# Expert pair slots rescheduled over the sixteen steps, expert weights loaded in four groups, and two tensor-engine waits relaxed

A Trainium2 kernel in raw Bass, reviewed for correctness before it was run.

## The reference

~~~python
import numpy as np
import jax
import jax.numpy as jnp
def _softmax(x, axis=-1):
    return jax.nn.softmax(x, axis=axis)
def _gelu(x):
    return jax.nn.gelu(x, approximate=True)
def _silu(x):
    return jax.nn.silu(x)
def _sigmoid(x):
    return jax.nn.sigmoid(x)
def _layernorm(x, axis=-1, eps=1e-05):
    m = jnp.mean(x, axis=axis, keepdims=True)
    v = jnp.var(x, axis=axis, keepdims=True)
    return (x - m) / jnp.sqrt(v + eps)
def _scatter_add(tgt, idx, src, axis=0):
    return tgt.at[idx].add(src)
def _segment_sum(src, seg, n):
    return jax.ops.segment_sum(src, seg, n)
kernel_name = 'mk_prb_d1_jaxref_r8_040e68'
def setup_inputs(seed: int=0):
    np.random.seed(seed)
    _w = jnp.asarray
    def _L0_attn_setup():
        import jax, jax.numpy as jnp
        import numpy as np
        from jax import lax
        B, L, H = (2, 128, 256)
        E, N, TR, K = (512, 16, 128, 4)
        key = jax.random.key(seed)
        ks = jax.random.split(key, 10)
        s = lambda d: 1.0 / np.sqrt(d)
        return {'input_states': jax.random.normal(ks[0], (B, L, H), jnp.float32), 'W_in': jax.random.normal(ks[1], (H, 2 * E), jnp.float32) * s(H), 'conv_kernel': jax.random.normal(ks[2], (E, 1, K), jnp.float32) * s(K), 'conv_bias': jax.random.normal(ks[3], (E,), jnp.float32) * 0.01, 'W_x': jax.random.normal(ks[4], (E, TR + 2 * N), jnp.float32) * s(E), 'W_dt': jax.random.normal(ks[5], (TR, E), jnp.float32) * s(TR), 'b_dt': jax.random.normal(ks[6], (E,), jnp.float32) * 0.01, 'W_out': jax.random.normal(ks[7], (E, H), jnp.float32) * s(E), 'A_log': jax.random.uniform(ks[8], (E, N), jnp.float32, 0.0, 2.0), 'D': jax.random.normal(ks[9], (E,), jnp.float32)}
    _L0_attn_in = _L0_attn_setup()
    def _L0_ffn_setup():
        import jax, jax.numpy as jnp
        import numpy as np
        B, S, H, E, K, I = (2, 128, 256, 32, 8, 96)
        key = jax.random.key(seed)
        ks = jax.random.split(key, 5)
        scaled = lambda k, shp, fan: jax.random.normal(k, shp, jnp.float32) * fan ** (-0.5)
        return {'hidden_states': jax.random.normal(ks[0], (B, S, H), jnp.float32), 'router_w': scaled(ks[1], (E, H), H), 'w_gate': scaled(ks[2], (E, H, I), H), 'w_up': scaled(ks[3], (E, H, I), H), 'w_down': scaled(ks[4], (E, I, H), I)}
    _L0_ffn_in = _L0_ffn_setup()
    _d = {'L0_attn_input_states': _L0_attn_in['input_states'], 'L0_attn_W_in': _L0_attn_in['W_in'], 'L0_attn_conv_kernel': _L0_attn_in['conv_kernel'], 'L0_attn_conv_bias': _L0_attn_in['conv_bias'], 'L0_attn_W_x': _L0_attn_in['W_x'], 'L0_attn_W_dt': _L0_attn_in['W_dt'], 'L0_attn_b_dt': _L0_attn_in['b_dt'], 'L0_attn_W_out': _L0_attn_in['W_out'], 'L0_attn_A_log': _L0_attn_in['A_log'], 'L0_attn_D': _L0_attn_in['D'], 'L0_ffn_router_w': _L0_ffn_in['router_w'], 'L0_ffn_w_gate': _L0_ffn_in['w_gate'], 'L0_ffn_w_up': _L0_ffn_in['w_up'], 'L0_ffn_w_down': _L0_ffn_in['w_down']}
    _x0 = _d['L0_attn_input_states']
    _d['L0_attn_input_states'] = jax.random.normal(jax.random.fold_in(jax.random.key(seed), 1), (16, 256, 256), dtype=_x0.dtype)
    del _x0
    return _d
def reference(L0_attn_input_states, L0_attn_W_in, L0_attn_conv_kernel, L0_attn_conv_bias, L0_attn_W_x, L0_attn_W_dt, L0_attn_b_dt, L0_attn_W_out, L0_attn_A_log, L0_attn_D, L0_ffn_router_w, L0_ffn_w_gate, L0_ffn_w_up, L0_ffn_w_down):
    def _L0_attn_ref(input_states, W_in, conv_kernel, conv_bias, W_x, W_dt, b_dt, W_out, A_log, D):
        import jax, jax.numpy as jnp
        import numpy as np
        from jax import lax
        B, L, H = (2, 128, 256)
        E, N, TR, K = (512, 16, 128, 4)
        b, l, _ = input_states.shape
        dtype = input_states.dtype
        proj = jnp.einsum('blh,he->bel', input_states, W_in)
        hidden, gate = jnp.split(proj, 2, axis=1)
        x = lax.conv_general_dilated(hidden, conv_kernel, window_strides=(1,), padding=((K - 1, K - 1),), feature_group_count=E)[..., :l]
        hidden = jax.nn.silu(x + conv_bias[None, :, None])
        hs_ble = hidden.transpose(0, 2, 1)
        ssm_p = jnp.einsum('ble,ed->bld', hs_ble, W_x)
        dt, Bm, Cm = jnp.split(ssm_p, [TR, TR + N], axis=-1)
        dts = jax.nn.softplus(jnp.einsum('blr,re->ble', dt, W_dt) + b_dt)
        A = -jnp.exp(A_log.astype(jnp.float32))
        dA = jnp.exp(dts[..., None] * A[None, None])
        dBu = dts[..., None] * Bm[:, :, None, :] * hs_ble[..., None]
        def step(state, inp):
            a, bu, c = inp
            state = a * state + bu
            y = jnp.einsum('ben,bn->be', state.astype(dtype), c)
            return (state, y)
        init = jnp.zeros((b, E, N), dtype=dtype)
        _, ys = lax.scan(step, init, (dA.transpose(1, 0, 2, 3), dBu.transpose(1, 0, 2, 3), Cm.transpose(1, 0, 2)))
        scan_out = ys.transpose(1, 2, 0)
        y = (scan_out + hidden * D[None, :, None]) * jax.nn.silu(gate)
        return jnp.einsum('bel,eh->blh', y, W_out)
    def _L0_ffn_ref(hidden_states, router_w, w_gate, w_up, w_down):
        import jax, jax.numpy as jnp
        import numpy as np
        B, S, H, E, K, I = (2, 128, 256, 32, 8, 96)
        Bq, Sq, Hd = hidden_states.shape
        x = hidden_states.reshape(-1, Hd)
        logits = x @ router_w.T
        probs = jax.nn.softmax(logits.astype(jnp.float32), axis=-1)
        rw, sel = jax.lax.top_k(probs, K)
        rw = rw / jnp.sum(rw, axis=-1, keepdims=True)
        rw = rw.astype(x.dtype)
        def body(acc, operand):
            e, wg, wu, wd = operand
            w_e = jnp.sum(jnp.where(sel == e, rw, jnp.zeros_like(rw)), axis=-1)
            h = jax.nn.silu(x @ wg) * (x @ wu)
            return (acc + h @ wd * w_e[:, None], None)
        acc0 = jnp.zeros_like(x)
        acc, _ = jax.lax.scan(body, acc0, (jnp.arange(E), w_gate, w_up, w_down))
        return acc.reshape(Bq, Sq, Hd)
    x = L0_attn_input_states
    xn = _layernorm(x, axis=-1)
    x = x + _L0_attn_ref(xn, L0_attn_W_in, L0_attn_conv_kernel, L0_attn_conv_bias, L0_attn_W_x, L0_attn_W_dt, L0_attn_b_dt, L0_attn_W_out, L0_attn_A_log, L0_attn_D) + _L0_ffn_ref(xn, L0_ffn_router_w, L0_ffn_w_gate, L0_ffn_w_up, L0_ffn_w_down)
    return x
_drawn_inputs = setup_inputs
def setup_inputs(seed=0):
    import zlib
    import numpy as np
    out = dict(_drawn_inputs(seed))
    spreads = {}
    factors = {'L0_attn_conv_bias': 8.0, 'L0_attn_b_dt': 22.201}
    for name, (base, spread) in spreads.items():
        noise = np.random.default_rng([zlib.crc32(name.encode()), seed]).standard_normal(out[name].shape)
        drawn = base * np.exp(spread * noise) if base else spread * noise
        out[name] = jnp.asarray(drawn.astype(out[name].dtype))
    for name, factor in factors.items():
        out[name] = (out[name] * factor).astype(out[name].dtype)
    return out
~~~

## The kernel before

This version passed the check below.

~~~python
from contextlib import ExitStack
import concourse.bass as bass
from concourse import mybir
F32 = mybir.dt.float32
ALU = mybir.AluOpType
ACT = mybir.ActivationFunctionType
AX_X = mybir.AxisListType.X
P = 128
def build(nc, x_d, w_in_d, conv_k_d, conv_b_d, w_x_d, w_dt_d, b_dt_d, w_out_d, a_log_d, d_d,
          router_d, w_gate_d, w_up_d, w_down_d, out_d):
    BLOCKS, T, H = x_d.shape
    E, NS = a_log_d.shape
    TAPS = conv_k_d.shape[2]
    R = w_dt_d.shape[0]
    X, _, U = w_gate_d.shape
    TT, HT, ET = T // P, H // P, E // P
    UT = X * U // P
    PAIRS = UT // 2
    TOPK = 8
    assert (TT, HT, ET, R, NS) == (2, 2, 4, P, 16) and BLOCKS % 2 == 0 and UT == 24
    PAIR_AT = [s for s in range(NS) if s % 4 != 1]
    assert len(PAIR_AT) == PAIRS
    FRONT = ["xnT", "logits", "hid0", "hid1", "gate0", "gate1", "weightsT", "low", "C", "dt0", "dt1"]
    READER = {"logits": "V", "gate0": "V", "gate1": "V"}
    NA = sum(READER.get(k, "A") == "A" for k in FRONT)
    NV = len(FRONT) - NA
    FRONT_AT = {s + 1: k for s, k in enumerate(FRONT)}
    GROUP = 3
    GROUPS = PAIRS // GROUP
    BCH = 4
    PIECES = []
    for e in range(4):
        for t in range(3):
            lo, hi = max(e * U, t * P), min((e + 1) * U, (t + 1) * P)
            if lo < hi:
                PIECES.append((t, lo - t * P, hi - t * P, e))
    TRI = 2 * GROUP // 3
    with ExitStack() as ctx:
        def sb(name, shape):
            return ctx.enter_context(nc.sbuf_tensor(name, shape, F32))
        def pb(name, shape):
            return ctx.enter_context(nc.psum_tensor(name, shape, F32))
        def sem(name):
            return ctx.enter_context(nc.semaphore(name))
        w_gate = sb("w_gate", [P, HT, UT * P])
        w_up = sb("w_up", [P, HT, UT * P])
        w_down = sb("w_down", [P, UT, H])
        w_in = sb("w_in", [P, HT, 2 * E])
        w_x = sb("w_x", [P, ET, R + 2 * NS])
        w_dt = sb("w_dt", [P, E])
        w_out = sb("w_out", [P, ET, H])
        router = sb("router", [P, HT, X])
        router_rows = sb("router_rows", [X, H])
        ident = sb("ident", [P, P])
        neg_a = sb("neg_a", [P, ET, NS])
        conv_k = sb("conv_k", [P, ET, TAPS])
        conv_b = sb("conv_b", [P, ET])
        b_dt = sb("b_dt", [P, ET])
        d_half = sb("d_half", [P, ET])
        x_in = sb("x_in", [P, TT, H])
        stats = sb("stats", [P, TT, 6])
        moments = sb("moments", [P, TT, 2])
        var_eps = sb("var_eps", [P, TT])
        minus_half = sb("minus_half", [P, TT])
        eps = sb("eps", [P, TT])
        rstd = sb("rstd", [P, TT])
        xn = sb("xn", [P, TT, H])
        xnT = sb("xnT", [P, 2, HT, T])
        lmax = sb("lmax", [P, TT])
        logit = sb("logit", [P, TT, X])
        expl = sb("expl", [P, TT, X])
        top = sb("top", [P, TT, TOPK])
        rest = sb("rest", [P, TT, X])
        topsum = sb("topsum", [P, TT])
        inv = sb("inv", [P, TT])
        rw = sb("rw", [P, TT, X])
        rwT = sb("rwT", [X, T])
        hp = sb("hp", [P, ET, T + TAPS - 1])
        conv = sb("conv", [P, ET, T])
        tmp = sb("tmp", [P, ET, T])
        u2 = sb("u2", [P, 2, ET, T])
        gate2 = sb("gate2", [P, 2, ET, T])
        dt = sb("dt", [P, 2, ET, T])
        du2 = sb("du2", [P, 2, ET, T])
        low = sb("low", [P, T])
        bcT = sb("bcT", [2 * NS, T])
        c_tok = sb("c_tok", [P, 2, TT, 2 * NS])
        b_rep = sb("b_rep", [P, NS, T])
        rw_rep = sb("rw_rep", [P, 2, 2 * GROUP, T])
        decay = sb("decay", [P, 2, ET, T])
        state = sb("state", [P, 2, ET, T])
        acc = sb("acc", [P, TT, E])
        moe = sb("moe", [P, 3, 2, T])
        res = sb("res", [P, TT, H])
        pair_ps = pb("pair_ps", [P, 2, 2, 2, T])
        turn_ps = pb("turn_ps", [P, TT, E])
        out_ps = pb("out_ps", [P, TT, H])
        front_ps = pb("front_ps", [P, 2, T])
        rw_dram = nc.dram_tensor("rw_dram", [2, X, T], F32).ap()
        b_dram = nc.dram_tensor("b_dram", [2, NS, T], F32).ap()
        w_small_loaded = sem("w_small_loaded")
        w_front_loaded = sem("w_front_loaded")
        w_pair_loaded = sem("w_pair_loaded")
        w_late_loaded = sem("w_late_loaded")
        zeroed = sem("zeroed")
        started = sem("started")
        ident_ready = sem("ident_ready")
        router_turned = sem("router_turned")
        router_ready = sem("router_ready")
        a_exp = sem("a_exp")
        a_ready = sem("a_ready")
        x_loaded = sem("x_loaded")
        stats_ready = sem("stats_ready")
        moments_ready = sem("moments_ready")
        var_ready = sem("var_ready")
        rstd_ready = sem("rstd_ready")
        xn_ready = sem("xn_ready")
        front_filled = sem("front_filled")
        front_read_a = sem("front_read_a")
        front_read_v = sem("front_read_v")
        lmax_ready = sem("lmax_ready")
        expl_ready = sem("expl_ready")
        top_ready = sem("top_ready")
        rw_step = sem("rw_step")
        rw_ready = sem("rw_ready")
        rw_stored = sem("rw_stored")
        b_stored = sem("b_stored")
        gate_tanh = sem("gate_tanh")
        gate_ready = sem("gate_ready")
        conv_step = sem("conv_step")
        conv_tanh = sem("conv_tanh")
        u2_ready = sem("u2_ready")
        z_ready = sem("z_ready")
        nabs_ready = sem("nabs_ready")
        soft_step = sem("soft_step")
        dt_ready = sem("dt_ready")
        du_ready = sem("du_ready")
        b_loaded = [sem(f"b_loaded{c}") for c in range(NS // BCH)]
        rw_loaded = [sem(f"rw_loaded{g}") for g in range(2)]
        decay_ready = sem("decay_ready")
        b_ready = sem("b_ready")
        scanned = sem("scanned")
        turned = sem("turned")
        added = sem("added")
        pair_filled = sem("pair_filled")
        pair_tanh = sem("pair_tanh")
        pair_mul = sem("pair_mul")
        pair_ready = sem("pair_ready")
        pair_used = sem("pair_used")
        y_turned = sem("y_turned")
        y_step = sem("y_step")
        y_ready = sem("y_ready")
        out_filled = sem("out_filled")
        res_loaded = sem("res_loaded")
        res_ready = sem("res_ready")
        stored = sem("stored")
        def wait_alone(eng, signal, value):
            if not isinstance(value, int):
                eng.wait_ge(started, 1)
            eng.wait_ge(signal, value)
        def act_reads(k):
            return sum(READER.get(f, "A") == "A" for f in FRONT[:k])
        def blocks(eng, body):
            body(0, 0, True, False)
            with eng.Fori(0, (BLOCKS - 2) // 2) as g:
                body(2 * g + 1, 1, False, False)
                body(2 * g + 2, 0, False, False)
            body(BLOCKS - 1, 1, False, True)
        block = ctx.enter_context(nc.Block())
        @block.sync
        def _(sp):
            def tokens(dram, i):
                return dram[i, :, :] if isinstance(i, int) else dram[bass.ds(i, 1), :, :].rearrange("o t h -> (o t) h")
            def load_x(i):
                sp.dma_start(x_in[:, :, :], tokens(x_d, i).rearrange("(c p) h -> p c h", p=P)).then_inc(x_loaded, 16)
            def load_res(i):
                sp.dma_start(res[:, :, :], tokens(x_d, i).rearrange("(c p) h -> p c h", p=P)).then_inc(res_loaded, 16)
            def load_rw(i, q, group):
                for t, lo, hi, e in PIECES:
                    dst = rw_rep[lo:hi, group % 2, t::3, :]
                    first = group * TRI * 4 + e
                    src = rw_dram[q, first:first + 4 * (TRI - 1) + 1:4, :]
                    sp.dma_start(dst, src[None, :, :].broadcast_to([hi - lo, TRI, T])).then_inc(rw_loaded[group % 2], 16)
            def load_b(q, c):
                src = b_dram[q, c * BCH:(c + 1) * BCH, :]
                sp.dma_start(b_rep[:, c * BCH:(c + 1) * BCH, :], src[None, :, :].broadcast_to([P, BCH, T])).then_inc(b_loaded[c], 16)
            load_x(0)
            sp.dma_start(router_rows[:, :], router_d).then_inc(w_small_loaded, 16)
            sp.dma_start(neg_a[:, :, :], a_log_d.rearrange("(c p) n -> p c n", p=P)).then_inc(w_small_loaded, 16)
            sp.dma_start(conv_k[:, :, :], conv_k_d.rearrange("(c p) o k -> p c (o k)", p=P)).then_inc(w_small_loaded, 16)
            for dst, src in ((conv_b, conv_b_d), (b_dt, b_dt_d), (d_half, d_d)):
                sp.dma_start(dst[:, :], src.rearrange("(c p) -> p c", p=P), allow_slow_non_contiguous=True).then_inc(w_small_loaded, 16)
            sp.dma_start(w_in[:, :, :], w_in_d.rearrange("(k p) e -> p k e", p=P)).then_inc(w_front_loaded, 16)
            sp.dma_start(w_x[:, :, :], w_x_d.rearrange("(k p) e -> p k e", p=P)).then_inc(w_front_loaded, 16)
            sp.dma_start(w_dt[:, :], w_dt_d).then_inc(w_front_loaded, 16)
            for k in range(HT):
                for dst, src in ((w_gate, w_gate_d), (w_up, w_up_d)):
                    sp.dma_start(dst[:, k, :].rearrange("p (e i) -> p e i", e=X),
                                 src[:, k * P:(k + 1) * P, :].rearrange("e p i -> p e i")).then_inc(w_pair_loaded, 16)
            sp.dma_start(w_down[:, :, :], w_down_d.rearrange("e i h -> (e i) h").rearrange("(j p) h -> p j h", p=P)).then_inc(w_late_loaded, 16)
            sp.dma_start(w_out[:, :, :], w_out_d.rearrange("(k p) h -> p k h", p=P)).then_inc(w_late_loaded, 16)
            sp.wait_ge(xn_ready, 1)
            load_x(1)
            sp.wait_ge(rw_stored, 16)
            load_rw(0, 0, 0)
            load_rw(0, 0, 1)
            sp.wait_ge(b_stored, 16)
            for c in range(NS // BCH):
                load_b(0, c)
            def store(i):
                wait_alone(sp, res_ready, i + 1)
                sp.dma_start(tokens(out_d, i).rearrange("(c p) h -> p c h", p=P), res[:, :, :]).then_inc(stored, 16)
            def residual(i, first):
                if not first:
                    wait_alone(sp, stored, i * 16)
                load_res(i)
            def main(i, q, first, last, ahead):
                if ahead:
                    sp.wait_ge(x_loaded, (i + 2) * 16)
                    sp.wait_ge(xn_ready, i + 2)
                    load_x(i + 2)
                if not first:
                    store(i - 1)
                    residual(i, False)
                else:
                    residual(0, True)
                for group in (2, 3):
                    sp.wait_ge(pair_ready, i * PAIRS + (group - 1) * GROUP)
                    load_rw(i, q, group)
                if last:
                    return
                wait_alone(sp, rw_stored, (i + 2) * 16)
                sp.wait_ge(pair_ready, i * PAIRS + 3 * GROUP)
                load_rw(i + 1, 1 - q, 0)
                wait_alone(sp, b_stored, (i + 2) * 16)
                for c in range(NS // BCH):
                    sp.wait_ge(b_ready, i * NS + (c + 1) * BCH)
                    load_b(1 - q, c)
                sp.wait_ge(pair_ready, (i + 1) * PAIRS)
                load_rw(i + 1, 1 - q, 1)
            main(0, 0, True, False, True)
            with sp.Fori(0, (BLOCKS - 2) // 2 - 1) as g:
                main(2 * g + 1, 1, False, False, True)
                main(2 * g + 2, 0, False, False, True)
            main(BLOCKS - 3, 1, False, False, True)
            main(BLOCKS - 2, 0, False, False, False)
            main(BLOCKS - 1, 1, False, True, False)
            store(BLOCKS - 1)
            sp.wait_ge(stored, BLOCKS * 16)
            sp.wait_ge(rw_stored, BLOCKS * 16)
            sp.wait_ge(b_stored, BLOCKS * 16)
        @block.gpsimd
        def _(pool):
            pool.memset(minus_half[:, :], -0.5).then_inc(started, 1)
            pool.memset(eps[:, :], 1e-5).then_inc(started, 1)
            pool.memset(ident[:, :], 0.0).then_inc(zeroed, 1)
            pool.memset(hp[:, :, 0:TAPS - 1], 0.0).then_inc(zeroed, 1)
            pool.memset(decay[:, :, :, 0:1], 0.0).then_inc(zeroed, 1)
            pool.wait_ge(zeroed, 1)
            pool.affine_select(out=ident[:, :], in_=ident[:, :], compare_op=ALU.not_equal, fill=1.0, base=0,
                               pattern=[[-1, P]], channel_multiplier=1).then_inc(ident_ready, 1)
            def norm(i):
                pool.wait_ge(started, 2)
                pool.wait_ge(moments_ready, i + 1)
                pool.tensor_tensor(var_eps[:, :], moments[:, :, 1], eps[:, :], ALU.add).then_inc(var_ready, 1)
                pool.wait_ge(var_ready, i + 1)
                pool.tensor_tensor(rstd[:, :], var_eps[:, :], minus_half[:, :], ALU.pow).then_inc(rstd_ready, 1)
            def step_input(i, q):
                pool.wait_ge(dt_ready, i + 1)
                pool.tensor_tensor(du2[:, q, :, :], u2[:, q, :, :], dt[:, q, :, :], ALU.mult).then_inc(du_ready, 1)
            def state_input(i, q, n, m):
                if n == 0:
                    pool.wait_ge(du_ready, i + 1)
                if n % BCH == 0:
                    pool.wait_ge(b_loaded[n // BCH], (i + 1) * 16)
                if not (isinstance(i, int) and i == 0 and n < 2):
                    pool.wait_ge(turned, i * NS + n - 1)
                pool.tensor_tensor(state[:, m, :, :], du2[:, q, :, :],
                                   b_rep[:, n, :][:, None, :].broadcast_to([P, ET, T]), ALU.mult).then_inc(b_ready, 1)
            def weigh(i, p):
                if p % GROUP == 0:
                    group = p // GROUP
                    pool.wait_ge(rw_loaded[group % 2], (i * (GROUPS // 2) + group // 2 + 1) * 16 * len(PIECES))
                pool.wait_ge(pair_mul, i * PAIRS + p + 1)
                k = 2 * (p % GROUP)
                pool.tensor_tensor(moe[:, p % 3, :, :], moe[:, p % 3, :, :],
                                   rw_rep[:, (p // GROUP) % 2, k:k + 2, :], ALU.mult).then_inc(pair_ready, 1)
            norm(0)
            step_input(0, 0)
            state_input(0, 0, 0, 0)
            def main(i, q, first, last):
                for s in range(NS):
                    if s < NS - 1:
                        state_input(i, q, s + 1, (s + 1) % 2)
                    elif not last:
                        state_input(i + 1, 1 - q, 0, 0)
                    if s in PAIR_AT:
                        weigh(i, PAIR_AT.index(s))
                    if not last and s == 0:
                        norm(i + 1)
                    if not last and s == 13:
                        step_input(i + 1, 1 - q)
            blocks(pool, main)
        @block.scalar
        def _(act):
            act.wait_ge(w_small_loaded, 6 * 16)
            act.activation(neg_a[:, :, :], neg_a[:, :, :], ACT.Exp).then_inc(a_exp, 1)
            act.wait_ge(router_turned, 1)
            act.activation(router[:, :, :], front_ps[:, 0, 0:HT * X].rearrange("p (k e) -> p k e", k=HT), ACT.Copy).then_inc(router_ready, 1)
            def decays(i, q, n, m):
                if n == 0:
                    act.wait_ge(dt_ready, i + 1)
                if isinstance(i, int) and i == 0 and n < 2:
                    act.wait_ge(zeroed, 3)
                else:
                    act.wait_ge(scanned, i * NS + n - 1)
                for e in range(ET):
                    last = act.activation(decay[:, m, e, 1:T], dt[:, q, e, 1:T], ACT.Exp, scale=neg_a[:, e, n:n + 1])
                last.then_inc(decay_ready, 1)
            def pair(i, p):
                act.wait_ge(pair_filled, i * PAIRS + p + 1)
                if not (isinstance(i, int) and i == 0 and p < 3):
                    act.wait_ge(pair_used, i * PAIRS + p - 2)
                act.activation(moe[:, p % 3, :, :], pair_ps[:, p % 2, 0, :, :], ACT.Tanh, scale=0.5).then_inc(pair_tanh, 1)
            def front(k, i, q):
                name = FRONT[k]
                act.wait_ge(front_filled, i * len(FRONT) + k + 1)
                if name == "xnT":
                    act.activation(xnT[:, q, :, :], front_ps[:, :, :], ACT.Copy).then_inc(front_read_a, 1)
                elif name in ("hid0", "hid1"):
                    e = 2 * (name == "hid1")
                    if name == "hid0":
                        act.wait_ge(zeroed, 3)
                    if not (isinstance(i, int) and i == 0):
                        act.wait_ge(conv_step, i * 3)
                    act.activation(hp[:, e:e + 2, TAPS - 1:], front_ps[:, :, :], ACT.Copy).then_inc(front_read_a, 1)
                elif name in ("gate0", "gate1"):
                    e = 2 * (name == "gate1")
                    act.activation(gate2[:, q, e:e + 2, :], front_ps[:, :, :], ACT.Tanh, scale=0.5).then_inc(gate_tanh, 1)
                elif name == "weightsT":
                    if not (isinstance(i, int) and i == 0):
                        act.wait_ge(rw_stored, i * 16)
                    act.activation(rwT[:, :], front_ps[0:X, 0, :], ACT.Copy).then_inc(front_read_a, 1)
                    act.wait_ge(front_read_a, i * NA + act_reads(k) + 1)
                    act.dma_start(rw_dram[q, :, :], rwT[:, :]).then_inc(rw_stored, 16)
                elif name == "low":
                    if not (isinstance(i, int) and i == 0):
                        act.wait_ge(b_stored, i * 16)
                    act.activation(bcT[:, :], front_ps[0:2 * NS, 1, :], ACT.Copy, scale=0.5)
                    act.activation(low[:, :], front_ps[:, 0, :], ACT.Copy, scale=0.5).then_inc(front_read_a, 1)
                    act.wait_ge(front_read_a, i * NA + act_reads(k) + 1)
                    act.dma_start(b_dram[q, :, :], bcT[0:NS, :]).then_inc(b_stored, 16)
                elif name == "C":
                    act.activation(c_tok[:, q, :, :], front_ps[:, 0, 0:TT * 2 * NS].rearrange("p (t n) -> p t n", t=TT),
                                   ACT.Copy, scale=0.5).then_inc(front_read_a, 1)
                elif name in ("dt0", "dt1"):
                    e = 2 * (name == "dt1")
                    for j in range(2):
                        last = act.activation(conv[:, e + j, :], front_ps[:, j, :], ACT.Identity, bias=b_dt[:, e + j:e + j + 1])
                    last.then_inc(front_read_a, 1)
            def router_exp(i):
                act.wait_ge(lmax_ready, i * 2 + 2)
                act.activation(expl[:, :, :], logit[:, :, :], ACT.Exp).then_inc(expl_ready, 1)
            def conv_first(i):
                act.wait_ge(front_read_a, i * NA + act_reads(FRONT.index("hid1")) + 1)
                if not (isinstance(i, int) and i == 0):
                    act.wait_ge(dt_ready, i)
                for e in range(ET):
                    last = act.activation(conv[:, e, :], hp[:, e, 0:T], ACT.Identity, bias=conv_b[:, e:e + 1], scale=conv_k[:, e, 0:1])
                last.then_inc(z_ready, 1)
            def conv_silu(i):
                act.wait_ge(conv_step, i * 3 + 3)
                act.activation(tmp[:, :, :], conv[:, :, :], ACT.Tanh, scale=0.5).then_inc(conv_tanh, 1)
            def softplus(i):
                act.wait_ge(nabs_ready, i + 1)
                act.activation(tmp[:, :, :], tmp[:, :, :], ACT.Exp).then_inc(soft_step, 1)
                act.wait_ge(soft_step, 2 * i + 1)
                act.activation(tmp[:, :, :], tmp[:, :, :], ACT.Ln, bias=1.0).then_inc(soft_step, 1)
            def front_at(s, i, q):
                if s in FRONT_AT:
                    front(s - 1, i, q)
                if s == 3:
                    router_exp(i)
                if s == 4:
                    conv_first(i)
                if s == 6:
                    conv_silu(i)
                if s == 12:
                    softplus(i)
            for s in range(NS):
                front_at(s, 0, 0)
            decays(0, 0, 0, 0)
            def main(i, q, first, last):
                for s in range(NS):
                    if s < NS - 1:
                        decays(i, q, s + 1, (s + 1) % 2)
                    elif not last:
                        decays(i + 1, 1 - q, 0, 0)
                    if s in PAIR_AT:
                        pair(i, PAIR_AT.index(s))
                    if not last:
                        front_at(s, i + 1, 1 - q)
            blocks(act, main)
        @block.vector
        def _(dve):
            dve.wait_ge(a_exp, 1)
            dve.tensor_scalar(neg_a[:, :, :], neg_a[:, :, :], -1.0, None, ALU.mult).then_inc(a_ready, 1)
            dve.tensor_scalar(d_half[:, :], d_half[:, :], 0.5, None, ALU.mult).then_inc(a_ready, 1)
            def norm(i):
                dve.wait_ge(x_loaded, (i + 1) * 16)
                for c in range(TT):
                    last = dve.bn_stats(stats[:, c, :], x_in[:, c, :])
                last.then_inc(stats_ready, 1)
                wait_alone(dve, stats_ready, i + 1)
                for c in range(TT):
                    last = dve.bn_aggr(moments[:, c, :], stats[:, c, :])
                last.then_inc(moments_ready, 1)
            def normed(i):
                dve.wait_ge(rstd_ready, i + 1)
                if not (isinstance(i, int) and i == 0):
                    dve.wait_ge(front_filled, (i - 1) * len(FRONT) + 1)
                for c in range(TT):
                    last = dve.tensor_scalar(xn[:, c, :], x_in[:, c, :], moments[:, c, 0:1], rstd[:, c:c + 1],
                                             ALU.subtract, ALU.mult)
                last.then_inc(xn_ready, 1)
            def logits(i):
                ps = front_ps[:, 0, 0:TT * X].rearrange("p (t e) -> p t e", t=TT)
                dve.wait_ge(front_filled, i * len(FRONT) + FRONT.index("logits") + 1)
                dve.tensor_reduce(lmax[:, :], ps, AX_X, ALU.max).then_inc(lmax_ready, 1)
                dve.wait_ge(lmax_ready, 2 * i + 1)
                dve.tensor_tensor(logit[:, :, :], ps, lmax[:, :, None].broadcast_to([P, TT, X]), ALU.subtract).then_inc(lmax_ready, 1)
            def route(i):
                wait_alone(dve, expl_ready, i + 1)
                for c in range(TT):
                    last = dve.max(top[:, c, :], expl[:, c, :])
                last.then_inc(top_ready, 1)
                wait_alone(dve, top_ready, i + 1)
                for c in range(TT):
                    dve.match_replace(rest[:, c, :], top[:, c, :], expl[:, c, :], -1.0)
                dve.tensor_reduce(topsum[:, :], top[:, :, :], AX_X, ALU.add).then_inc(rw_step, 1)
                dve.wait_ge(rw_step, 3 * i + 1)
                dve.reciprocal(inv[:, :], topsum[:, :]).then_inc(rw_step, 1)
                dve.scalar_tensor_tensor(out=rest[:, :, :], in0=rest[:, :, :], scalar=0.0, in1=expl[:, :, :],
                                         op0=ALU.is_lt, op1=ALU.mult).then_inc(rw_step, 1)
                dve.wait_ge(rw_step, 3 * i + 3)
                if not (isinstance(i, int) and i == 0):
                    dve.wait_ge(front_filled, (i - 1) * len(FRONT) + FRONT.index("weightsT") + 1)
                dve.scalar_tensor_tensor(out=rw[:, :, :], in0=rest[:, :, :], scalar=0.5,
                                         in1=inv[:, :, None].broadcast_to([P, TT, X]), op0=ALU.mult, op1=ALU.mult).then_inc(rw_ready, 1)
            def gate(i, q, k):
                name = FRONT[k]
                e = 2 * (name == "gate1")
                dve.wait_ge(gate_tanh, 2 * i + e // 2 + 1)
                dve.scalar_tensor_tensor(out=gate2[:, q, e:e + 2, :], in0=gate2[:, q, e:e + 2, :], scalar=1.0,
                                         in1=front_ps[:, :, :], op0=ALU.add, op1=ALU.mult).then_inc(front_read_v, 1)
            def taps(i):
                dve.wait_ge(z_ready, i + 1)
                for k in range(1, TAPS):
                    if k > 1:
                        dve.wait_ge(conv_step, 3 * i + k - 1)
                    for e in range(ET):
                        last = dve.scalar_tensor_tensor(out=conv[:, e, :], in0=hp[:, e, k:k + T], scalar=conv_k[:, e, k:k + 1],
                                                        in1=conv[:, e, :], op0=ALU.mult, op1=ALU.add)
                    last.then_inc(conv_step, 1)
            def silu(i, q):
                dve.wait_ge(conv_tanh, i + 1)
                dve.scalar_tensor_tensor(out=u2[:, q, :, :], in0=tmp[:, :, :], scalar=1.0, in1=conv[:, :, :],
                                         op0=ALU.add, op1=ALU.mult).then_inc(u2_ready, 1)
            def minus_abs(i):
                dve.wait_ge(front_read_a, (i + 1) * NA)
                dve.scalar_tensor_tensor(out=tmp[:, :, :], in0=conv[:, :, :], scalar=-1.0, in1=conv[:, :, :],
                                         op0=ALU.mult, op1=ALU.min).then_inc(nabs_ready, 1)
            def steps(i, q):
                dve.wait_ge(soft_step, 2 * i + 2)
                dve.scalar_tensor_tensor(out=dt[:, q, :, :], in0=conv[:, :, :], scalar=0.0, in1=tmp[:, :, :],
                                         op0=ALU.max, op1=ALU.add).then_inc(dt_ready, 1)
            def scan(i, n, m):
                dve.wait_ge(decay_ready, i * NS + n + 1)
                dve.wait_ge(b_ready, i * NS + n + 1)
                h = state[:, m, :, :].rearrange("p e t -> p (e t)")
                dve.tensor_tensor_scan(h, decay[:, m, :, :].rearrange("p e t -> p (e t)"), h, 0.0,
                                       ALU.mult, ALU.add).then_inc(scanned, 1)
            def add_state(i, q, n):
                for c in range(TT):
                    dve.wait_ge(turned, i * NS + n + 1)
                    scale = c_tok[:, q, c, NS + n:NS + n + 1]
                    if n == 0:
                        if not (isinstance(i, int) and i == 0):
                            dve.wait_ge(y_turned, i)
                        last = dve.tensor_scalar(acc[:, c, :], turn_ps[:, c, :], scale, None, ALU.mult)
                    else:
                        dve.wait_ge(added, i * NS + n)
                        last = dve.scalar_tensor_tensor(out=acc[:, c, :], in0=turn_ps[:, c, :], scalar=scale,
                                                        in1=acc[:, c, :], op0=ALU.mult, op1=ALU.add)
                last.then_inc(added, 1)
            def pair(i, p):
                dve.wait_ge(pair_tanh, i * PAIRS + p + 1)
                m = moe[:, p % 3, :, :]
                dve.scalar_tensor_tensor(out=m, in0=m, scalar=1.0, in1=pair_ps[:, p % 2, 0, :, :],
                                         op0=ALU.add, op1=ALU.mult).then_inc(y_step, 1)
                dve.wait_ge(y_step, i * PAIRS + p + 1)
                dve.tensor_tensor(m, m, pair_ps[:, p % 2, 1, :, :], ALU.mult).then_inc(pair_mul, 1)
            def gated(i, q):
                dve.wait_ge(y_turned, i + 1)
                for e in range(ET):
                    last = dve.scalar_tensor_tensor(out=u2[:, q, e, :], in0=u2[:, q, e, :], scalar=d_half[:, e:e + 1],
                                                    in1=turn_ps[:, e // 2, (e % 2) * T:(e % 2 + 1) * T], op0=ALU.mult, op1=ALU.add)
                last.then_inc(y_ready, 1)
                dve.wait_ge(y_ready, 2 * i + 1)
                dve.scalar_tensor_tensor(out=u2[:, q, :, :], in0=u2[:, q, :, :], scalar=0.5, in1=gate2[:, q, :, :],
                                         op0=ALU.mult, op1=ALU.mult).then_inc(y_ready, 1)
            def total(i):
                dve.wait_ge(out_filled, i + 1)
                dve.wait_ge(res_loaded, (i + 1) * 16)
                dve.tensor_tensor(res[:, :, :], res[:, :, :], out_ps[:, :, :], ALU.add).then_inc(res_ready, 1)
            def front_at(s, i, q):
                if s == 0:
                    norm(i)
                    normed(i)
                if s == 2:
                    logits(i)
                if s == 3:
                    route(i)
                if s == 5:
                    taps(i)
                    gate(i, q, s - 1)
                if s == 6:
                    gate(i, q, s - 1)
                    silu(i, q)
                if s == 11:
                    minus_abs(i)
                if s == 12:
                    steps(i, q)
            for s in range(NS):
                front_at(s, 0, 0)
            def main(i, q, first, last):
                for s in range(NS):
                    scan(i, s, s % 2)
                    if s == 1 and not first:
                        gated(i - 1, 1 - q)
                    if s > 0:
                        add_state(i, q, s - 1)
                    elif not first:
                        add_state(i - 1, 1 - q, NS - 1)
                    if s in PAIR_AT:
                        pair(i, PAIR_AT.index(s))
                    if s == 2 and not first:
                        total(i - 1)
                    if not last:
                        front_at(s, i + 1, 1 - q)
            blocks(dve, main)
            end = BLOCKS - 1
            add_state(end, 1, NS - 1)
            gated(end, 1)
            total(end)
        @block.tensor
        def _(pe):
            pe.wait_ge(ident_ready, 1)
            pe.wait_ge(w_small_loaded, 6 * 16)
            for k in range(HT):
                last = pe.transpose(front_ps[:, 0, k * X:(k + 1) * X], router_rows[:, k * P:(k + 1) * P], ident[0:X, 0:X])
            last.then_inc(router_turned, 1)
            def front(k, i, q):
                name = FRONT[k]
                before = FRONT[k - 1]
                if not (isinstance(i, int) and i == 0 and k == 0):
                    if k == 0:
                        pe.wait_ge(front_read_a, i * NA)
                    elif before == "logits":
                        pe.wait_ge(lmax_ready, 2 * i + 2)
                    elif before in ("gate0", "gate1"):
                        pe.wait_ge(front_read_v, 2 * i + FRONT[:k].count("gate0") + FRONT[:k].count("gate1"))
                    else:
                        pe.wait_ge(front_read_a, i * NA + act_reads(k))
                else:
                    pe.wait_ge(router_ready, 1)
                if name == "xnT":
                    pe.wait_ge(xn_ready, i + 1)
                    for h in range(HT):
                        for c in range(TT):
                            last = pe.transpose(front_ps[:, h, c * P:(c + 1) * P], xn[:, c, h * P:(h + 1) * P], ident[:, :])
                elif name == "logits":
                    for c in range(TT):
                        for h in range(HT):
                            last = pe.matmul(front_ps[:, 0, c * X:(c + 1) * X], xnT[:, q, h, c * P:(c + 1) * P], router[:, h, :],
                                             start=(h == 0), stop=(h == HT - 1))
                elif name in ("hid0", "hid1", "gate0", "gate1"):
                    if isinstance(i, int) and i == 0:
                        pe.wait_ge(w_front_loaded, 3 * 16)
                    for j in range(2):
                        m = 2 * (k - FRONT.index("hid0")) + j
                        for h in range(HT):
                            last = pe.matmul(front_ps[:, j, :], w_in[:, h, m * P:(m + 1) * P], xnT[:, q, h, :],
                                             start=(h == 0), stop=(h == HT - 1))
                elif name == "weightsT":
                    pe.wait_ge(rw_ready, i + 1)
                    for c in range(TT):
                        last = pe.transpose(front_ps[0:X, 0, c * P:(c + 1) * P], rw[:, c, :], ident[:, :])
                elif name == "low":
                    pe.wait_ge(u2_ready, i + 1)
                    for e in range(ET):
                        last = pe.matmul(front_ps[:, 0, :], w_x[:, e, 0:R], u2[:, q, e, :], start=(e == 0), stop=(e == ET - 1))
                    for e in range(ET):
                        last = pe.matmul(front_ps[0:2 * NS, 1, :], w_x[:, e, R:R + 2 * NS], u2[:, q, e, :],
                                         start=(e == 0), stop=(e == ET - 1))
                elif name == "C":
                    for c in range(TT):
                        last = pe.matmul(front_ps[:, 0, c * 2 * NS:(c + 1) * 2 * NS], bcT[:, c * P:(c + 1) * P],
                                         ident[0:2 * NS, 0:2 * NS], start=True, stop=True)
                elif name in ("dt0", "dt1"):
                    for j in range(2):
                        m = 2 * (name == "dt1") + j
                        last = pe.matmul(front_ps[:, j, :], w_dt[:, m * P:(m + 1) * P], low[:, :], start=True, stop=True)
                last.then_inc(front_filled, 1)
            def turn(i, n, m):
                pe.wait_ge(scanned, i * NS + n + 1)
                if n > 0:
                    pe.wait_ge(added, i * NS + n)
                elif not (isinstance(i, int) and i == 0):
                    pe.wait_ge(y_ready, 2 * i)
                for c in range(TT):
                    for e in range(ET):
                        last = pe.transpose(turn_ps[:, c, e * P:(e + 1) * P], state[:, m, e, c * P:(c + 1) * P], ident[:, :])
                last.then_inc(turned, 1)
            def turn_y(i):
                pe.wait_ge(added, (i + 1) * NS)
                for e in range(ET):
                    for c in range(TT):
                        at = (e % 2) * T + c * P
                        last = pe.transpose(turn_ps[:, e // 2, at:at + P], acc[:, c, e * P:(e + 1) * P], ident[:, :])
                last.then_inc(y_turned, 1)
            def pair_in(i, q, p):
                if isinstance(i, int) and i == 0 and p == 0:
                    pe.wait_ge(w_pair_loaded, 4 * 16)
                if not (isinstance(i, int) and i == 0 and p < 2):
                    pe.wait_ge(pair_mul, i * PAIRS + p - 1)
                for which, w in ((0, w_gate), (1, w_up)):
                    for j in range(2):
                        t = 2 * p + j
                        for h in range(HT):
                            last = pe.matmul(pair_ps[:, p % 2, which, j, :], w[:, h, t * P:(t + 1) * P], xnT[:, q, h, :],
                                             start=(h == 0), stop=(h == HT - 1))
                last.then_inc(pair_filled, 1)
            def pair_out(i, p):
                if isinstance(i, int) and i == 0 and p == 0:
                    pe.wait_ge(w_late_loaded, 2 * 16)
                pe.wait_ge(pair_ready, i * PAIRS + p + 1)
                if p == 0 and not (isinstance(i, int) and i == 0):
                    pe.wait_ge(res_ready, i)
                for j in range(2):
                    for c in range(TT):
                        last = pe.matmul(out_ps[:, c, :], moe[:, p % 3, j, c * P:(c + 1) * P], w_down[:, 2 * p + j, :],
                                         start=(p == 0 and j == 0 and c == 0), stop=False, skip_group_check=True)
                last.then_inc(pair_used, 1)
            def project_y(i, q):
                pe.wait_ge(y_ready, 2 * i + 2)
                for e in range(ET):
                    for c in range(TT):
                        last = pe.matmul(out_ps[:, c, :], u2[:, q, e, c * P:(c + 1) * P], w_out[:, e, :],
                                         start=False, stop=(e == ET - 1), skip_group_check=True)
                last.then_inc(out_filled, 1)
            for k in range(len(FRONT)):
                front(k, 0, 0)
            def main(i, q, first, last):
                for s in range(NS):
                    if s == 1 and not first:
                        turn_y(i - 1)
                    if s in PAIR_AT:
                        p = PAIR_AT.index(s)
                        pair_in(i, q, p)
                        if p >= 2:
                            pair_out(i, p - 2)
                        elif not first:
                            pair_out(i - 1, PAIRS - 2 + p)
                    if s == 2 and not first:
                        project_y(i - 1, 1 - q)
                    if s > 0:
                        turn(i, s - 1, (s - 1) % 2)
                    elif not first:
                        turn(i - 1, NS - 1, 1)
                    if not last and s in FRONT_AT:
                        front(s - 1, i + 1, 1 - q)
            blocks(pe, main)
            end = BLOCKS - 1
            turn(end, NS - 1, 1)
            pair_out(end, PAIRS - 2)
            pair_out(end, PAIRS - 1)
            turn_y(end)
            project_y(end, 1)
_INS = ['L0_attn_input_states', 'L0_attn_W_in', 'L0_attn_conv_kernel', 'L0_attn_conv_bias', 'L0_attn_W_x',
        'L0_attn_W_dt', 'L0_attn_b_dt', 'L0_attn_W_out', 'L0_attn_A_log', 'L0_attn_D', 'L0_ffn_router_w',
        'L0_ffn_w_gate', 'L0_ffn_w_up', 'L0_ffn_w_down']
def kernel(**inputs):
    import numpy as _np
    import concourse.bacc as _bacc
    from concourse import mybir as _mybir
    from concourse.bass_utils import run_bass_kernel_spmd as _run
    nc = _bacc.Bacc("TRN2", target_bir_lowering=False, num_devices=1)
    arrays, args = {}, []
    for name in _INS:
        a = _np.ascontiguousarray(inputs[name])
        arrays[f"in_{name}_dram"] = a
        args.append(nc.dram_tensor(f"in_{name}_dram", a.shape, _mybir.dt.from_np(a.dtype), kind="ExternalInput").ap())
    shape = inputs['L0_attn_input_states'].shape
    args.append(nc.dram_tensor("out_0_dram", shape, _mybir.dt.float32, kind="ExternalOutput").ap())
    build(nc, *args)
    r = _run(nc, [arrays], core_ids=[0])
    return r.results[0]["out_0_dram"]
~~~

## The change

The change shortens start-up and evens out the steady state of a fused layer (selective scan plus a 32-expert mixture). Expert gate, up and down weights now arrive in four groups, each with its own semaphore, so the first expert pair can start once a quarter of the weights has landed, and `w_out` is awaited only where the output projection needs it. The twelve expert pairs move to steps 0-4, 7, 8, 10-12, 14 and 15. The first state transpose of a block waits only for the half of the gating that reads `turn_ps`.

~~~diff
--- before.py
+++ after.py
@@ -17,9 +17,9 @@
     UT = X * U // P
     PAIRS = UT // 2
     TOPK = 8
     assert (TT, HT, ET, R, NS) == (2, 2, 4, P, 16) and BLOCKS % 2 == 0 and UT == 24
-    PAIR_AT = [s for s in range(NS) if s % 4 != 1]
+    PAIR_AT = [s for s in range(NS) if s not in (5, 6, 9, 13)]
     assert len(PAIR_AT) == PAIRS
     FRONT = ["xnT", "logits", "hid0", "hid1", "gate0", "gate1", "weightsT", "low", "C", "dt0", "dt1"]
     READER = {"logits": "V", "gate0": "V", "gate1": "V"}
     NA = sum(READER.get(k, "A") == "A" for k in FRONT)
@@ -99,9 +99,9 @@
         rw_dram = nc.dram_tensor("rw_dram", [2, X, T], F32).ap()
         b_dram = nc.dram_tensor("b_dram", [2, NS, T], F32).ap()
         w_small_loaded = sem("w_small_loaded")
         w_front_loaded = sem("w_front_loaded")
-        w_pair_loaded = sem("w_pair_loaded")
+        w_pair_loaded = [sem(f"w_pair_loaded{g}") for g in range(GROUPS)]
         w_late_loaded = sem("w_late_loaded")
         zeroed = sem("zeroed")
         started = sem("started")
         ident_ready = sem("ident_ready")
@@ -192,16 +192,19 @@
                 sp.dma_start(dst[:, :], src.rearrange("(c p) -> p c", p=P), allow_slow_non_contiguous=True).then_inc(w_small_loaded, 16)
             sp.dma_start(w_in[:, :, :], w_in_d.rearrange("(k p) e -> p k e", p=P)).then_inc(w_front_loaded, 16)
             sp.dma_start(w_x[:, :, :], w_x_d.rearrange("(k p) e -> p k e", p=P)).then_inc(w_front_loaded, 16)
             sp.dma_start(w_dt[:, :], w_dt_d).then_inc(w_front_loaded, 16)
-            for k in range(HT):
-                for dst, src in ((w_gate, w_gate_d), (w_up, w_up_d)):
-                    sp.dma_start(dst[:, k, :].rearrange("p (e i) -> p e i", e=X),
-                                 src[:, k * P:(k + 1) * P, :].rearrange("e p i -> p e i")).then_inc(w_pair_loaded, 16)
-            sp.dma_start(w_down[:, :, :], w_down_d.rearrange("e i h -> (e i) h").rearrange("(j p) h -> p j h", p=P)).then_inc(w_late_loaded, 16)
-            sp.dma_start(w_out[:, :, :], w_out_d.rearrange("(k p) h -> p k h", p=P)).then_inc(w_late_loaded, 16)
             sp.wait_ge(xn_ready, 1)
             load_x(1)
+            down_rows = w_down_d.rearrange("e i h -> (e i) h").rearrange("(j p) h -> p j h", p=P)
+            for g in range(GROUPS):
+                es, js = X // GROUPS, UT // GROUPS
+                for k in range(HT):
+                    for dst, src in ((w_gate, w_gate_d), (w_up, w_up_d)):
+                        sp.dma_start(dst[:, k, g * js * P:(g + 1) * js * P].rearrange("p (e i) -> p e i", e=es),
+                                     src[g * es:(g + 1) * es, k * P:(k + 1) * P, :].rearrange("e p i -> p e i")).then_inc(w_pair_loaded[g], 16)
+                sp.dma_start(w_down[:, g * js:(g + 1) * js, :], down_rows[:, g * js:(g + 1) * js, :]).then_inc(w_pair_loaded[g], 16)
+            sp.dma_start(w_out[:, :, :], w_out_d.rearrange("(k p) h -> p k h", p=P)).then_inc(w_late_loaded, 16)
             sp.wait_ge(rw_stored, 16)
             load_rw(0, 0, 0)
             load_rw(0, 0, 1)
             sp.wait_ge(b_stored, 16)
@@ -616,9 +619,9 @@
                 pe.wait_ge(scanned, i * NS + n + 1)
                 if n > 0:
                     pe.wait_ge(added, i * NS + n)
                 elif not (isinstance(i, int) and i == 0):
-                    pe.wait_ge(y_ready, 2 * i)
+                    pe.wait_ge(y_ready, 2 * i - 1)
                 for c in range(TT):
                     for e in range(ET):
                         last = pe.transpose(turn_ps[:, c, e * P:(e + 1) * P], state[:, m, e, c * P:(c + 1) * P], ident[:, :])
                 last.then_inc(turned, 1)
@@ -629,10 +632,10 @@
                         at = (e % 2) * T + c * P
                         last = pe.transpose(turn_ps[:, e // 2, at:at + P], acc[:, c, e * P:(e + 1) * P], ident[:, :])
                 last.then_inc(y_turned, 1)
             def pair_in(i, q, p):
-                if isinstance(i, int) and i == 0 and p == 0:
-                    pe.wait_ge(w_pair_loaded, 4 * 16)
+                if isinstance(i, int) and i == 0 and p % GROUP == 0:
+                    pe.wait_ge(w_pair_loaded[p // GROUP], 5 * 16)
                 if not (isinstance(i, int) and i == 0 and p < 2):
                     pe.wait_ge(pair_mul, i * PAIRS + p - 1)
                 for which, w in ((0, w_gate), (1, w_up)):
                     for j in range(2):
@@ -641,10 +644,8 @@
                             last = pe.matmul(pair_ps[:, p % 2, which, j, :], w[:, h, t * P:(t + 1) * P], xnT[:, q, h, :],
                                              start=(h == 0), stop=(h == HT - 1))
                 last.then_inc(pair_filled, 1)
             def pair_out(i, p):
-                if isinstance(i, int) and i == 0 and p == 0:
-                    pe.wait_ge(w_late_loaded, 2 * 16)
                 pe.wait_ge(pair_ready, i * PAIRS + p + 1)
                 if p == 0 and not (isinstance(i, int) and i == 0):
                     pe.wait_ge(res_ready, i)
                 for j in range(2):
@@ -652,8 +653,10 @@
                         last = pe.matmul(out_ps[:, c, :], moe[:, p % 3, j, c * P:(c + 1) * P], w_down[:, 2 * p + j, :],
                                          start=(p == 0 and j == 0 and c == 0), stop=False, skip_group_check=True)
                 last.then_inc(pair_used, 1)
             def project_y(i, q):
+                if isinstance(i, int) and i == 0:
+                    pe.wait_ge(w_late_loaded, 16)
                 pe.wait_ge(y_ready, 2 * i + 2)
                 for e in range(ET):
                     for c in range(TT):
                         last = pe.matmul(out_ps[:, c, :], u2[:, q, e, c * P:(c + 1) * P], w_out[:, e, :],
~~~

## The check

The check is the build for the chip, then a run in the instruction-level simulator with its race detector on. The run must end, and the outputs must be finite and agree with the reference within bounds. The ways it can end:

A. it passes
B. a data race: two accesses to the same memory (SBUF, PSUM or DRAM) that nothing orders, a PSUM bank conflict among them
C. a semaphore race: a wait that different increments can meet, or an increment or clear that is not ordered with a wait and can change what the wait sees
D. deadlock or hang: instructions wait on each other for ever, whether the build finds the cycle, the simulator stops, or the run times out
E. NaN or inf turns up in an output or on the way
F. wrong values: finite, but they differ from the reference by more than the check allows
G. a read of memory that was never written or still holds another tile's data, or an access out of bounds
H. the build refuses the kernel: no space, an operand or instruction that the hardware rules do not allow, or a check of the builder such as low-precision accumulation
I. the chip stops the program with an error

## The review, before the run

**Weight groups.** `es, js = X // GROUPS, UT // GROUPS` gives 8 experts and 6 column tiles, and 6·128 = 8·96 = 768, so the rearranged shapes match. Pair p uses tiles 2p and 2p+1, so pairs 3g to 3g+2 use exactly group g. Each semaphore gets 2·2+1 = 5 DMAs, which matches `5 * 16`. `pair_out(0, p)` follows `pair_in(0, p)` on the tensor queue, so the `w_down` slice is covered. Safe.

**Start-up order on sync.** The front needs only `w_small` and `w_front`, both still issued before `sp.wait_ge(xn_ready, 1)`. No cycle there.

**`y_ready` at `2 * i - 1`.** `gated(i-1)` increments to 2i-1 after its last read of `turn_ps`. The second half touches only `u2` and `gate2`. `turn(i, 0)` overwrites only `turn_ps`. Safe.

**Pair buffers.** `pair_ps[p % 2]` is guarded by `pair_mul`, `moe[p % 3]` by `pair_used`, and `rw_rep` by `pair_ready`. All of these count pairs, not steps. PSUM use stays at 8 banks. Block 0 traced through all sixteen steps ends, because `pair_out(0, 0)` has no `res_ready` wait.

**Position of the pairs on the tensor queue (least trust).** `PAIR_AT` is now `[0, 1, 2, 3, 4, 7, 8, 10, 11, 12, 14, 15]`. In the tensor engine's `main`, the pair code stands before `if s == 2 and not first: project_y(i - 1, 1 - q)`.

- Before the change, s=2 held p=1, that is `pair_out(i-1, 11)`, followed by `project_y(i-1)`. `pair_out(i, 0)` came at s=3.
- Now s=1 holds p=1 and s=2 holds p=2. At s=2 the queue is therefore `pair_in(i, 2)`, `pair_out(i, 0)`, then `project_y(i-1)`.

`pair_out` with p=0 executes `pe.wait_ge(res_ready, i)`. In block 1 the steps are:

1. The tensor engine reaches s=2. `pair_mul` ≥ 13 and `pair_ready` ≥ 13 are met by pair 0 of block 1. It then waits for `res_ready` ≥ 1.
2. The only increment of `res_ready` is `total(0)` on the vector engine, which starts with `dve.wait_ge(out_filled, 1)`.
3. The only increment of `out_filled` to 1 is `project_y(0)`, which is behind the blocked wait on the in-order tensor queue.

The vector engine does not even reach `total(0)`. At s=2 it stops in `add_state(1, 1)`, waiting for `turned` ≥ 18, and `turn(1, 1)` is also behind the blocked `pair_out`. GpSimd, scalar and sync then run out of work. This is a cycle with no way out on the first trip of the loop. The wait itself is needed: `pair_out(i, 0)` restarts `out_ps`, which still lacks the projection of block i-1.

**`w_out` load.** `project_y` waits for `w_late_loaded` only under `isinstance(i, int) and i == 0`. The first call comes from the loop as `project_y(i - 1, ...)` with `i = 2 * g + 1`, a loop expression, and the integer calls are blocks BLOCKS-2 and BLOCKS-1. The wait is never emitted, so nothing orders the `w_out` DMA against the matmuls that read it. That is a second, real data race, but the run stops before any `project_y` is issued.

**Other.** There are only three more semaphores. Operand shapes and dtypes of the compute instructions are unchanged, and so are the numerics. No early uninitialised read was found.

Chances: A 1%, B 8%, C 1%, D 87%, E 0.5%, F 1%, G 0.5%, H 0.5%, I 0.5%.

Forecast: D

## The result

The version deadlocked.

~~~text
DeadlockException: Deadlock detected!
simulate(): machine quiescent with 22 timeline(s) still parked — deadlock:
  core 0 I-1172: parked on SemWait { wait: SyncWait { sync_type: semaphore, id: 120, ant_name: Some("front_filled"), wait_mode: sem_ge_reg, wait_value: None, wait_reg: Some("Activation_tmp_1168") }, receive_overhead_ns: 4 }
  core 0 I-2155: parked on SemWait { wait: SyncWait { sync_type: semaphore, id: 149, ant_name: Some("turned"), wait_mode: sem_ge_reg, wait_value: None, wait_reg: Some("DVE_tmp_2121") }, receive_overhead_ns: 11 }
  core 0 I-3545: parked on DeviceAcquire { device: Engine { engine: PE, component: WAIT_STAGE }, role: OTHER, parts: DeviceParts { mask: 65535, mode: 0 } }
  core 0 I-3545: parked on SemWait { wait: SyncWait { sync_type: semaphore, id: 161, ant_name: Some("res_ready"), wait_mode: sem_ge_reg, wait_value: None, wait_reg: Some("PE_tmp_3437") }, receive_overhead_ns: 29 }
  core 0 I-3546: parked on DeviceAcquire { device: Engine { engine: PE, component: WAIT_STAGE }, role: OTHER, parts: DeviceParts { mask: 65535, mode: 0 } }
  core 0 I-3547: parked on DeviceAcquire { device: Engine { engine: PE, component: WAIT_STAGE }, role: OTHER, parts: DeviceParts { mask: 65535, mode: 0 } }
  core 0 I-3548: parked on DeviceAcquire { device: Engine { engine: PE, component: WAIT_STAGE }, role: OTHER, parts: DeviceParts { mask: 65535, mode: 0 } }
  core 0 I-4838: parked on SemWait { wait: SyncWait { sync_type: semaphore, id: 161, ant_name: Some("res_ready"), wait_mode: sem_ge_reg, wait_value: None, wait_reg: Some("SP_tmp_164") }, receive_overhead_ns: 0 }
  core 0 I-4883: parked on DeviceAcquire { device: Engine { engine: PE, component: WAIT_STAGE }, role: OTHER, parts: DeviceParts { mask: 65535, mode: 0 } }
  core 0 I-570: parked on SemWait { wait: SyncWait { sync_type: semaphore, id: 149, ant_name: Some("turned"), wait_mode: sem_ge_reg, wait_value: None, wait_reg: Some("Pool_tmp_567") }, receive_overhead_ns: 35 }
  core 0 I-572: parked on DeviceAcquire { device: Engine { engine: Pool, component: WAIT_STAGE }, role: OTHER, parts: DeviceParts { mask: 65535, mode: 0 } }
  Core 0: PE waits for DVE, DVE waits for PE.
  The program has branches, so an instruction said to be still to come may never run.
  Core 0: PE is stuck at I-3545 (Matmult, kernel.py:653): res_ready (Sem161) is 0 and must be >= 1. DVE I-2168 (TensorTensor, kernel.py:518) would add 1, but comes 8 instructions after I-2155, where DVE is stuck; 3 more instructions would add to it.
[cut]
~~~

## The repair

A later version passed the same check. Against the failing version:

~~~diff
--- before.py
+++ after.py
@@ -541,14 +541,14 @@
                     scan(i, s, s % 2)
                     if s == 1 and not first:
                         gated(i - 1, 1 - q)
+                    if s == 2 and not first:
+                        total(i - 1)
                     if s > 0:
                         add_state(i, q, s - 1)
                     elif not first:
                         add_state(i - 1, 1 - q, NS - 1)
                     if s in PAIR_AT:
                         pair(i, PAIR_AT.index(s))
-                    if s == 2 and not first:
-                        total(i - 1)
                     if not last:
                         front_at(s, i + 1, 1 - q)
             blocks(dve, main)
@@ -668,6 +668,8 @@
                 for s in range(NS):
                     if s == 1 and not first:
                         turn_y(i - 1)
+                    if s == 2 and not first:
+                        project_y(i - 1, 1 - q)
                     if s in PAIR_AT:
                         p = PAIR_AT.index(s)
                         pair_in(i, q, p)
@@ -675,8 +677,6 @@
                             pair_out(i, p - 2)
                         elif not first:
                             pair_out(i - 1, PAIRS - 2 + p)
-                    if s == 2 and not first:
-                        project_y(i - 1, 1 - q)
                     if s > 0:
                         turn(i, s - 1, (s - 1) % 2)
                     elif not first:
~~~

## Which parts matter

Each of these was run through the same check:

- the repair without its part at lines 550 to 551 (from `if s == 2 and not first:`) of the failing version: failed with a data race ("RaceCondition: Single-core race (core 0) / READ(res) without proper synchronization with prior op WRITE(res) that updates res_loaded to 32, but this READ only waited on res_loaded >= 16. The prior op is SDMA packets on HWDGE queue of SP (qSPDynamicHW) engines 0,1,2,3,4,5,6,7,8,9,10,11,12,13,14,15 (#80 on engine 0). / Prior Instruction I-180 :  SP DMACopy out=[dt.float32@res_set:[[512, 128], [256, 2], [1, 256]], R64[SP_bcreg0_lo:SP_bcreg0_hi]] in=[dt.float32@in_L0_attn_input_states_dram_set:R[SP_tmp_178][[256, 128], [32768, 2], [1, 256]], R64[SP_bcreg0_lo")
- the repair without its part at lines 678 to 679 (from `if s == 2 and not first:`) of the failing version: failed with a data race ("PsumBankConflict: PSUM bank conflict (core 0): DVE READ(out_ps) and the earlier PE WRITE(out_ps) both use PSUM bank 6, partitions 0-31, and nothing orders them: the earlier instruction is PE instruction #734 and engine DVE is only synchronized with PE instructions through #722. Two engines may not access one 2048-byte PSUM bank within the same 32-partition quadrant at the same time, reads included and whether or not their bytes overlap (here partitions 0-127 on PE and 0-127 on DVE): the bank is one single-ported RAM per partition and the hardware does no")
- only the part of the repair at lines 544 to 544 (from `if s > 0:`) of the failing version: deadlocked, as before
- only the part of the repair at lines 550 to 551 (from `if s == 2 and not first:`) of the failing version: deadlocked, as before
- only the part of the repair at lines 671 to 671 (from `if s in PAIR_AT:`) of the failing version: deadlocked, as before
- only the part of the repair at lines 678 to 679 (from `if s == 2 and not first:`) of the failing version: deadlocked, as before

## Why

**The fault.** The new slot list is `PAIR_AT = [s for s in range(NS) if s not in (5, 6, 9, 13)]`. It moves the third pair of a block (p=2) from step 3 to step 2. In the tensor engine's `main`, the pair code stood before `if s == 2 and not first:` with its `project_y(i - 1, 1 - q)`. A pair with `p >= 2` calls `pair_out(i, p - 2)`, so step 2 now runs `pair_out(i, 0)` ahead of the previous block's projection.

**Waiter and holder.** The message asks for `res_ready` ≥ 1. With `pe.wait_ge(res_ready, i)` that means block 1, which is `2 * g + 1` at g = 0.

- Tensor queue, step 2 in code order: `pair_in(1, 2)`, `pair_out(1, 0)`, `project_y(0)`, `turn(1, 1)`. It stops at the second, the Matmult at kernel.py:653.
- Vector queue, step 2 in code order: `scan(1, 2)`, `add_state(1, 1)`, `pair(1, 2)`, `total(0)`. It stops at the second, on `turned` ≥ 1·16 + 1 + 1 = 18. The tool places the TensorTensor of `total` 8 instructions after that point.

The tensor engine needs `res_ready` from `total(0)`, which is behind the vector engine's wait. The vector engine needs `turned` from `turn(1, 1)`, which is behind the tensor engine's wait. A second cycle lies beneath the first: `total(0)` waits for `out_filled` ≥ 1, and `project_y(0)`, which gives it, is also behind the blocked `pair_out`.

The other parked engines follow. GpSimd waits for `turned`, sync waits for `res_ready` in `store`, and scalar waits for `front_filled`.

In the old order, step 2 held `pair_out(i - 1, 11)`, the projection and the turn. The `res_ready` wait came at step 3, after all three.

**The repair.** It makes two moves, and both are needed.

- `project_y` goes before the pair code on the tensor engine, so `out_filled` no longer depends on `pair_out(i, 0)`.
- `total` goes before `add_state` on the vector engine, so `res_ready` no longer depends on `turn(i, 1)`.

Inserting only the early `project_y` (line 671) still deadlocked, because `total` stayed behind `add_state`. Inserting only the early `total` (line 544) still deadlocked, because `out_filled` stayed behind `pair_out`. The late duplicates in those two runs sit behind the blocked waits, so they do not blur the reading.

The deletions at 550 to 551 and 678 to 679 keep each call single. Without the first, a second `total` reads `res` against the next `load_res`, reported as a race. Without the second, the extra `project_y(0)` raises `out_filled` once too often, so the wait of `total(1)` for 2 is met before `project_y(1)` has run, and its read of `out_ps` against that write is reported as a bank conflict. Counted from the code, PE instruction #734 is the last matmul of `project_y(1)` and #722 is the last transpose of `turn(2, 0)`. Each deletion alone deadlocks as before.

This is a cure. The `res_ready` wait remains, and it must, since `pair_out(i, 0)` restarts `out_ps`. Its producer can now run first.

The grouped weight loads, the `2 * i - 1` wait and the moved `w_late_loaded` wait are untouched by the repair, and the repaired version passes with them.

**Not settled.** Restoring the old `PAIR_AT`, or any other that keeps p=2 off step 2, was not run. The messages of the four single-part deadlocks are not printed, so their exact parking places are read from the code.

## On a chip

It would hang a chip too: the Trainium skill's page "TensorE: Matmul & The Clock Gate" says matmuls stay in program order, with only weight loads pulled ahead, so the blocked matmul holds back `project_y` and `turn`. The Trainium skill's page "Debugging Trainium Hangs" lists unsatisfiable semaphore waits as a cause of hangs; no run on a chip is shown.

## The review in hindsight

The forecast and the cause were right. The deciding step was writing out the tensor queue at s=2 under the new list ("`pair_in(i, 2)`, `pair_out(i, 0)`, then `project_y(i-1)`") and following `res_ready` through `total` to `out_filled`. The review also found the vector engine's stop on `turned` ≥ 18. The tool confirms the semaphore (it does not print the value), and the stop explains why this repair moves `total` as well.

One side claim went too far: "nothing orders the `w_out` DMA against the matmuls that read it. That is a second, real data race". It is true that the wait on `w_late_loaded` is never emitted. The repaired version keeps that code, issues `project_y`, and passes with the race detector on.

The indirect path was not checked. `load_b(0, c)` is issued after `w_out` on the same sync queue, and both transfers span 128 partitions. GpSimd waits for the full `b_loaded`, and `b_ready`, `scanned`, `added` and `y_ready` carry that on to `project_y`. The Trainium skill's page "DMA: Bandwidth & Descriptors" says a semaphore increment lands only after that DMA engine's earlier writes. Which edge the checker credited is not shown.

## What to carry to other kernels

When work moves to another step of a hand-ordered schedule, write out each engine's queue for that step and check that every wait's producer does not stand behind a wait that needs the waiter. Follow the chain through every engine it crosses: here moving the producer on one engine alone still deadlocked, and the repair that passed changed both queues. Before calling a DMA unordered because its own semaphore is not awaited, look for a later transfer on the same queue and DMA engines whose full count is awaited.
